# A change to a kernel

A Trainium2 kernel in raw Bass. Each change is traced through the code before it is run; then its result is given, and at the end why.

## The inputs

The reference program's inputs, by name, type and shape:

~~~text
x: float32 [32, 256, 256]
ctx_512: float32 [32, 77, 128]
L0_attn_W_theta: float32 [64, 256]
L0_attn_W_phi: float32 [64, 256]
L0_attn_W_g: float32 [256, 256]
L0_xattn_Wq: float32 [256, 1024]
L0_xattn_Wk: float32 [128, 1024]
L0_xattn_Wv: float32 [128, 1024]
L0_xattn_Wo: float32 [1024, 256]
L0_xattn_bo: float32 [256]
L0_ffn_router_indices: int32 [512, 2]
L0_ffn_routing_weights: float32 [512, 8]
L0_ffn_gate_up_proj: float32 [8, 256, 512]
L0_ffn_gate_up_proj_bias: float32 [8, 512]
L0_ffn_down_proj: float32 [8, 256, 256]
L0_ffn_down_proj_bias: float32 [8, 256]
L1_attn_Wq: float32 [256, 256]
L1_attn_Wk: float32 [256, 256]
L1_attn_Wv: float32 [256, 256]
L1_attn_Wg: float32 [256, 256]
L1_attn_Wgt: float32 [256, 16]
L1_attn_Wo: float32 [256, 256]
L1_xattn_Wq: float32 [256, 256]
L1_xattn_bq: float32 [256]
L1_xattn_Wk: float32 [128, 256]
L1_xattn_bk: float32 [256]
L1_xattn_Wv: float32 [128, 256]
L1_xattn_bv: float32 [256]
L1_ffn_gate_weight: float32 [8, 256]
L1_ffn_ln_gamma: float32 [256]
L1_ffn_ln_beta: float32 [256]
L1_ffn_wi: float32 [8, 256, 1024]
L1_ffn_wo: float32 [8, 1024, 256]
L1_ffn_conf_w1: float32 [128, 256]
L1_ffn_conf_b1: float32 [128]
L1_ffn_conf_w2: float32 [1, 128]
L1_ffn_conf_b2: float32 [1]
L1_ffn_comp_w: float32 [1, 256]
L1_ffn_comp_b: float32 [1]
~~~

## The kernel

This version passes the check below. Parts that the changes do not touch are left out, as marked.

~~~python
from contextlib import ExitStack
import concourse.bass as bass
from concourse import mybir
ALU = mybir.AluOpType
ACT = mybir.ActivationFunctionType
AX = mybir.AxisListType
F32 = mybir.dt.float32
BF16 = mybir.dt.bfloat16
I32 = mybir.dt.int32
P = 128
B, T, D = 32, 256, 256
NT = T // P
KD = D // P
LATENT = 64
def linear_attention(nc, res, ident, x_in, wthT, wphT, wgT, prefetch):
    L2 = 2 * LATENT
    with ExitStack() as ctx:
# ... lines 18 to 21 left out
        def sem(name):
# ... lines 23 to 37 left out
        weights, x_loaded, xn_ready, xT_done, xT_ready, tp_done, tp_ready = map(
            sem, "weights x_loaded xn_ready xT_done xT_ready tp_done tp_ready".split())
        tT_done, tT_ready, u_done, u_ready, v_done, v_ready, out_done, out_added = map(
            sem, "tT_done tT_ready u_done u_ready v_done v_ready out_done out_added".split())
# ... lines 42 to 67 left out
        def _(pe):
# ... lines 69 to 99 left out
            def out_mm(b):
                pe.wait_ge(v_ready, b + 1)
# ... lines 102 to 129 left out
        def _(act):
# ... lines 131 to 140 left out
            def copy_v(b):
                act.wait_ge(v_done, b + 1)
                nc.scalar.activation(v[:], ps_v[:], ACT.Copy, scale=D ** -0.5).then_inc(v_ready, 1)
# ... lines 144 to 182 left out
def cross_attention(nc, res, ident, half, eps, ctxT, ctx_loaded, w, w_loaded):
    H, HD, S = 16, 64, ctxT.shape[2]
# ... lines 185 to 189 left out
    U = len(UNITS)
    with ExitStack() as ctx:
# ... lines 192 to 215 left out
        def sem(name):
            return ctx.enter_context(nc.semaphore("B_" + name))
        stats, stats_seen, aggr, var_eps, rstd_ready, xn_ready, resid_ready, ctx_ready = map(
            sem, "stats stats_seen aggr var_eps rstd_ready xn_ready resid_ready ctx_ready".split())
        s_done, pT_done, av_done, q_done, k_done, v_done, xT_done, w_done = map(
            sem, "s_done pT_done av_done q_done k_done v_done xT_done w_done".split())
        exp_ready, pT_ready, oT_ready, q_ready, k_ready, v_ready, xT_ready = map(
            sem, "exp_ready pT_ready oT_ready q_ready k_ready v_ready xT_ready".split())
        max_ready, sub_ready, sum_ready, inv_ready, prob_ready, res_ready = map(
            sem, "max_ready sub_ready sum_ready inv_ready prob_ready res_ready".split())
# ... lines 226 to 248 left out
        def _(pe):
# ... lines 250 to 301 left out
            def body(b, more):
# ... lines 303 to 340 left out
                if more:
# ... lines 342 to 346 left out
                    pe.wait_ge(v_ready, b * 2 + 3)
                project_out(b, 0, 1)
                if more:
                    pe.wait_ge(sub_ready, b * U + 4)
                    scores(nb, 1)
                    pe.wait_ge(v_ready, b * 2 + 4)
# ... lines 353 to 370 left out
            pe.wait_ge(v_ready, 2)
# ... lines 372 to 375 left out
        def _(act):
# ... lines 377 to 380 left out
            def exponential(b, n):
                act.wait_ge(sub_ready, b * U + n + 1)
                nc.scalar.activation(prob[:, n % 2], prob[:, n % 2], ACT.Exp, scale=HD ** -0.5).then_inc(exp_ready, 1)
# ... lines 384 to 392 left out
            def copy_v(b, c, bank):
                act.wait_ge(v_done, b * 2 + c + 1)
                nc.scalar.activation(v[:, c * 512:(c + 1) * 512], ps_m[bank][0:S], ACT.Copy).then_inc(v_ready, 1)
# ... lines 396 to 442 left out
        def _(dve):
# ... lines 444 to 452 left out
            def norm_apply(b):
# ... lines 454 to 456 left out
                for t in range(NT):
                    last = nc.vector.tensor_scalar(xn[:, t], res[:, b, t], mv[:, t, 0:1], rstd[:, t:t + 1],
                                                   ALU.subtract, ALU.mult)
# ... lines 460 to 469 left out
            def normalise(b, n):
                p = prob[:, n % 2].rearrange("p (h k) -> p h k", k=S)
                dve.wait_ge(exp_ready, b * U + n + 1)
# ... lines 473 to 476 left out
                nc.vector.tensor_tensor(p, p, rinv[:, n].unsqueeze(2).to_broadcast([P, HU, S]), ALU.mult).then_inc(prob_ready, 1)
# ... lines 478 to 512 left out
def expert_ffn(nc, res, ident, half, idx_d, rw_d, wgu_d, bgu_d, wdn_d, bdn_d, prefetch):
# ... lines 514 to 516 left out
    with ExitStack() as ctx:
# ... lines 518 to 545 left out
        def sem(name):
            return ctx.enter_context(nc.semaphore("C_" + name))
        in_loaded, gu_loaded0, gu_loaded1, dn_loaded0, dn_loaded1, step, stats, aggr, var_eps, rstd_ready, xn_ready = map(
            sem, "in_loaded gu_loaded0 gu_loaded1 dn_loaded0 dn_loaded1 step stats aggr var_eps rstd_ready xn_ready".split())
        xT_done, xT_ready, coef_ready, cT_done, cT_ready, bias_done, acc_init = map(
            sem, "xT_done xT_ready coef_ready cT_done cT_ready bias_done acc_init".split())
        h_done, h_read, sig_ready, inter_step, inter_ready, d_done, d_read = map(
            sem, "h_done h_read sig_ready inter_step inter_ready d_done d_read".split())
# ... lines 554 to 584 left out
        def _(pool):
            nc.gpsimd.iota(hits[:, 0].bitcast(I32), [[1, E]], base=0, channel_multiplier=0).then_inc(step, 1)
# ... lines 587 to 656 left out
        def _(dve):
# ... lines 658 to 665 left out
            for t in range(TI):
                last = nc.vector.tensor_scalar(xn[:, t], res[:, t // NT, t % NT], mv[:, t, 0:1], rstd[:, t:t + 1],
                                               ALU.subtract, ALU.mult)
# ... lines 669 to 679 left out
            nc.vector.tensor_tensor(coef[:], hits[:], rw[:], ALU.mult).then_inc(coef_ready, 1)
# ... lines 681 to 686 left out
            def swiglu(e):
# ... lines 688 to 696 left out
                nc.vector.tensor_tensor(up[:], up[:], gate[:], ALU.mult).then_inc(inter_step, 1)
# ... lines 698 to 700 left out
                nc.vector.tensor_tensor(inter[:], up[:], sig[:], ALU.mult).then_inc(inter_ready, 1)
            def accumulate(e):
                for t in range(TI):
# ... lines 704 to 707 left out
                    nc.vector.scalar_tensor_tensor(r, ps_d[t // 2][:, t % 2], coef[:, t, bass.ds(e, 1)], r,
                                                   ALU.mult, ALU.add).then_inc(d_read, 1)
# ... lines 710 to 737 left out
def gated_retention(nc, res, ident, half, eps, w, w_loaded, prefetch):
    H, HD, U = RET_H, RET_D, RET_U
    HT = H // 2
    with ExitStack() as ctx:
# ... lines 742 to 745 left out
        wqk, wvg, wgt, wo, upto, after, head_mask, block_mask, sel, nsel = (w[k] for k in (
            "wqk", "wvg", "wgt", "wo",
            "upto",
            "after",
            "head_mask",
            "block_mask",
# ... lines 752 to 759 left out
        var1_eps = sb("var1_eps", [P, NT])
        r2 = sb("r2", [P, NT])
        rstd = sb("rstd", [P, NT])
        xn = sb("xn", [P, NT, D])
        xT = sb("xT", [P, KD, T])
        qk = sb("qk", [P, NT, 2, D])
        v_raw = sb("v_raw", [P, NT, D])
        g_raw = sb("g_raw", [P, NT, D])
        v = sb("v", [P, NT, H // 2, 3, HD])
        sq = sb("sq", [P, 3, NT, D])
        ssq = sb("ssq", [P, 3, NT])
        msq = sb("msq", [P, 3, NT])
        half6 = sb("half6", [P, 3, NT])
        half32 = sb("half32", [P, NT, H])
        rms = sb("rms", [P, 3, NT])
        za = sb("za", [P, NT, H])
        zm = sb("zm", [P, NT, H])
        ze = sb("ze", [P, NT, H])
        zl = sb("zl", [P, NT, H])
        ld = sb("ld", [P, NT, 4, 32])
        dec = sb("dec", [P, 2, H])
        F = sb("F", [P, NT, P], BF16)
        Fr = sb("Fr", [P, NT, P])
        q2T = sb("q2T", [P, NT, 2, 2, P])
        kT = sb("kT", [P, NT, 2, P])
        qd = sb("qd", [P, D])
        kd = sb("kd", [P, D])
        qdT = sb("qdT", [P, 2, P])
        state = sb("state", [P, 2, P])
        dexp = sb("dexp", [P, 2, HT * P])
        att = sb("att", [P, 2, HT, P])
        oT = sb("oT", [P, 2, T])
        o_raw = sb("o_raw", [P, NT, D])
        osq = sb("osq", [P, NT, H, HD])
        oss = sb("oss", [P, NT, H])
        oms = sb("oms", [P, NT, H])
        orms = sb("orms", [P, NT, H])
        eg = sb("eg", [P, NT, D])
        sg = sb("sg", [P, NT, D])
        y = sb("y", [P, NT, D])
        yT = sb("yT", [P, KD, T])
        ps_e = psum("ps_e", [P, 2, 512])
        ps_s = psum("ps_s", [P, 2, 512])
        ps_f = [psum(f"ps_f{i}", [P, 512]) for i in range(2)]
        ps_c = psum("ps_c", [P, 512])
        ps_oT = psum("ps_oT", [P, 2, T])
        c_bc, c_bcT, c_z = ps_c[:, 0:2 * H], ps_c[:, 64:64 + T], ps_c[:, 384:384 + NT * H]
        def sem(name):
            return ctx.enter_context(nc.semaphore("D_" + name))
        set_ready, stats, seen, aggr, var_eps, rstd_ready, xn_ready, resid_ready = map(
            sem, "set_ready stats seen aggr var_eps rstd_ready xn_ready resid_ready".split())
        xT_done, qk_done, vg_done, z_done, bc_done, bcT_done, qkT_done, qdT_done = map(
            sem, "xT_done qk_done vg_done z_done bc_done bcT_done qkT_done qdT_done".split())
        e_done, s_done, st_done, av_done, o_done, yT_done, w_done = map(
            sem, "e_done s_done st_done av_done o_done yT_done w_done".split())
        xT_ready, qk_raw, vg_raw, ssq_ready, ze_ready, zl_ready, dec_ready, qkT_ready, qdT_ready = map(
# ... lines 816 to 823 stand in the diff
        block = ctx.enter_context(nc.Block())
        def steps(engine, body):
            body(0, prev=False, nxt=True, nxt2=True)
            with engine.Fori(1, B - 2) as b:
                body(b, prev=True, nxt=True, nxt2=True)
            body(B - 2, prev=True, nxt=True, nxt2=False)
            body(B - 1, prev=True, nxt=False, nxt2=False)
        @block.sync
        def _(sp):
            prefetch(sp)
        LOADED = 16 * RET_LOADS
        @block.gpsimd
        def _(pool):
            def norm_scale(b, double):
                pool.wait_ge(aggr, b + 1)
                nc.gpsimd.tensor_tensor(veps[:], mv[:, :, 1], eps[:], ALU.add).then_inc(var_eps, 1)
                pool.wait_ge(var_eps, b + 1)
                if not double:
                    nc.gpsimd.tensor_tensor(rstd[:], veps[:], half[:], ALU.pow).then_inc(rstd_ready, 1)
                    return
                n = (b - 2) * 5
                nc.gpsimd.tensor_tensor(r1[:], veps[:], half[:], ALU.pow).then_inc(norm_step, 1)
                pool.wait_ge(norm_step, n + 1)
                nc.gpsimd.tensor_tensor(r1sq[:], r1[:], r1[:], ALU.mult).then_inc(norm_step, 1)
                pool.wait_ge(norm_step, n + 2)
                nc.gpsimd.tensor_tensor(var1[:], r1sq[:], mv[:, :, 1], ALU.mult).then_inc(norm_step, 1)
                pool.wait_ge(norm_step, n + 3)
                nc.gpsimd.tensor_tensor(var1_eps[:], var1[:], eps[:], ALU.add).then_inc(norm_step, 1)
                pool.wait_ge(norm_step, n + 4)
                nc.gpsimd.tensor_tensor(r2[:], var1_eps[:], half[:], ALU.pow).then_inc(norm_step, 1)
                pool.wait_ge(norm_step, n + 5)
                nc.gpsimd.tensor_tensor(rstd[:], r1[:], r2[:], ALU.mult).then_inc(rstd_ready, 1)
            def keep_residual(b):
                pool.wait_ge(xn_ready, b + 1)
                nc.gpsimd.tensor_copy(res[:, b], xn[:]).then_inc(resid_ready, 1)
            def qkv_scale(b):
                pool.wait_ge(ssq_ready, b * 6 + 6)
                pool.sem_inc(seen)
                nc.gpsimd.tensor_scalar(msq[:], ssq[:], 1.0 / D, 1e-6, ALU.mult, ALU.add).then_inc(msq_ready, 1)
                pool.wait_ge(msq_ready, b + 1)
                nc.gpsimd.tensor_tensor(rms[:], msq[:], half6[:], ALU.pow).then_inc(rms_ready, 1)
            def decayed(b):
                pool.wait_ge(qk_ready, b + 1)
                pool.wait_ge(dec_ready, b + 1)
                for dst, c, w, n in ((qd, 1, 0, 0), (kd, 0, 1, 1)):
                    last = nc.gpsimd.tensor_tensor(dst[:].rearrange("p (h d) -> p h d", d=HD),
                                                   qk[:, c, w].rearrange("p (h d) -> p h d", d=HD),
# ... lines 871 to 880 stand in the diff
                nc.gpsimd.tensor_scalar(oms[:], oss[:], 1.0 / HD, 1e-6, ALU.mult, ALU.add).then_inc(oms_ready, 1)
                pool.wait_ge(oms_ready, b + 1)
# ... lines 883 to 893 stand in the diff
                if nxt:
                    qkv_scale(b + 1)
                causal(b, 3)
                if nxt:
                    pool.wait_ge(st_done, b + 1)
                    decayed(b + 1)
            for i in range(3):
                nc.gpsimd.memset(half6[:, i], -0.5)
            nc.gpsimd.memset(half32[:], -0.5)
            nc.gpsimd.memset(v[:], 0.0)
            nc.gpsimd.memset(ld[:], 0.0).then_inc(set_ready, 1)
            for b in range(2):
                norm_scale(b, False)
                keep_residual(b)
            qkv_scale(0)
            decayed(0)
            steps(pool, body)
            out_scale(B - 1)
        @block.tensor
        def _(pe):
            def transpose_x(b):
                pe.wait_ge(xn_ready, b + 1)
                for k in range(KD):
                    for t in range(NT):
                        last = nc.tensor.transpose(ps_f[0][:, k * T + t * P:k * T + (t + 1) * P],
                                                   xn[:, t, k * P:(k + 1) * P], ident[:])
                last.then_inc(xT_done, 1)
            def project(b, t, w, bank, done):
                for k in range(KD):
                    last = nc.tensor.matmul(ps_f[bank][:], xT[:, k, t * P:(t + 1) * P], w[:, k], start=k == 0, stop=k == KD - 1)
                last.then_inc(done, 1)
            def gates(b):
                for t in range(NT):
                    for k in range(KD):
                        last = nc.tensor.matmul(c_z[:, t * H:(t + 1) * H], xT[:, k, t * P:(t + 1) * P], wgt[:, k],
                                                start=k == 0, stop=k == KD - 1)
                last.then_inc(z_done, 1)
            def running_sums(b):
                pe.wait_ge(ld_ready, b + 1)
                nc.tensor.matmul(c_bc[:, 0:H], upto[:], ld[:, 1, 0, 0:H], start=True, stop=True)
                nc.tensor.matmul(c_bc[:, H:2 * H], after[:], ld[:, 0, 0, 0:H], start=True, stop=True).then_inc(bc_done, 1)
                for c in range(NT):
                    last = nc.tensor.matmul(c_bcT[:, c * P:(c + 1) * P], ld[:, c].rearrange("p s h -> p (s h)"), upto[:],
                                            start=True, stop=True)
                last.then_inc(bcT_done, 1)
            def transpose_qk(b, c, bank):
                pe.wait_ge(qk_ready, b + 1)
                for w in range(2):
                    for hf in range(2):
                        last = nc.tensor.transpose(ps_f[bank][:, (w * 2 + hf) * P:(w * 2 + hf + 1) * P],
                                                   qk[:, c, w, hf * P:(hf + 1) * P], ident[:])
                last.then_inc(qkT_done, 1)
            def transpose_qd(b):
                pe.wait_ge(kqd_ready, b + 1)
                for hf in range(2):
                    last = nc.tensor.transpose(ps_f[1][:, hf * P:(hf + 1) * P], qd[:, hf * P:(hf + 1) * P], ident[:])
                last.then_inc(qdT_done, 1)
            def exponents(b, n):
                c, r = n // 2, n % 2
                for bank in range(2):
                    pl = r * HT + bank * 4
# ... lines 955 to 966 left out
            def values(b, n):
                c, r = n // 2, n % 2
                pe.wait_ge(att_ready, b * U + n + 1)
                for e in range(2):
                    for hf in range(2):
                        for bank in range(2):
                            pair = hf * 4 + 2 * r + bank
                            rows = slice(32 * (2 * hf + bank), 32 * (2 * hf + bank) + 32)
                            last = nc.tensor.matmul(ps_oT[rows, r, c * P:(c + 1) * P],
                                                    v[:, c, pair].rearrange("p a d -> p (a d)")[:, e * HD:e * HD + 32],
                                                    att[:, n % 2, bank * 4 + hf * 2 + e],
                                                    start=n == 0 and e == 0, stop=n == U - 1 and e == 1, skip_group_check=True)
                last.then_inc(av_done, 1)
            def state_update(b):
                for hf in range(2):
                    last = nc.tensor.matmul(ps_f[0][:, hf * P:(hf + 1) * P], kd[:, hf * P:(hf + 1) * P],
                                            v[:, 0, hf * 4:(hf + 1) * 4, 0:3:2], start=True, stop=True)
                last.then_inc(st_done, 1)
            def cross(b):
                pe.wait_ge(state_ready, b + 1)
                for r in range(2):
                    for hf in range(2):
                        nc.tensor.matmul(ps_oT[hf * 64:(hf + 1) * 64, r, P:T], state[:, hf, r * 64:(r + 1) * 64], qdT[:, hf],
                                         start=False, stop=False, skip_group_check=True)
            def transpose_o(b):
                pe.wait_ge(oT_ready, b + 1)
                for t in range(NT):
                    for r in range(2):
                        last = nc.tensor.transpose(ps_f[1][:, t * D + r * P:t * D + (r + 1) * P],
                                                   oT[:, r, t * P:(t + 1) * P], ident[:])
                last.then_inc(o_done, 1)
            def transpose_y(b):
                pe.wait_ge(y_ready, b + 1)
                for k in range(KD):
                    for t in range(NT):
                        last = nc.tensor.transpose(ps_f[0][:, k * T + t * P:k * T + (t + 1) * P],
                                                   y[:, t, k * P:(k + 1) * P], ident[:])
                last.then_inc(yT_done, 1)
            def project_out(b):
                pe.wait_ge(yT_ready, b + 1)
                for t in range(NT):
                    for k in range(KD):
                        last = nc.tensor.matmul(ps_f[0][:, t * D:(t + 1) * D], yT[:, k, t * P:(t + 1) * P], wo[:, k],
                                                start=k == 0, stop=k == KD - 1)
                last.then_inc(w_done, 1)
            def body(b, prev, nxt, nxt2):
                nb = b + 1
                pe.wait_ge(f_ready, b + 1)
                exponents(b, 0)
                pe.wait_ge(qkT_ready, b * 2 + 2)
                products(b, 0)
                if nxt:
                    transpose_x(nb)
                if prev:
                    pe.wait_ge(qdT_ready, b + 1)
                    transpose_o(b - 1)
                pe.wait_ge(exp_ready, b * U + 1)
                exponents(b, 1)
                if nxt:
                    pe.wait_ge(xT_ready, nb + 1)
# ... lines 1027 to 1033 stand in the diff
                    pe.wait_ge(o_ready, b)
                if nxt:
                    project(nb, 1, wqk, 1, qk_done)
                pe.wait_ge(v_ready, b + 1)
                if prev:
                    pe.wait_ge(oT_ready, b)
                values(b, 0)
                pe.wait_ge(exp_ready, b * U + 2)
                exponents(b, 2)
# ... lines 1043 to 1049 stand in the diff
                    pe.wait_ge(qk_raw, b * 2 + 4)
                    project(nb, 1, wvg, 1, vg_done)
                    running_sums(nb)
                if prev:
                    if nxt:
                        pe.wait_ge(vg_raw, b * 2 + 3)
# ... lines 1056 to 1062 stand in the diff
                values(b, 2)
                pe.wait_ge(kqd_ready, b + 1)
                if prev:
                    pe.wait_ge(res_ready, b)
                elif nxt:
                    pe.wait_ge(vg_raw, b * 2 + 3)
                state_update(b)
                if nxt:
                    pe.wait_ge(vg_raw, b * 2 + 4)
                    transpose_qk(nb, 0, 1)
                cross(b)
                values(b, 3)
                if nxt:
                    transpose_qk(nb, 1, 0)
                    pe.wait_ge(qkT_ready, b * 2 + 3)
                    transpose_qd(nb)
            pe.wait_ge(w_loaded, LOADED)
            pe.wait_ge(set_ready, 1)
            transpose_x(0)
            pe.wait_ge(xT_ready, 1)
            project(0, 0, wqk, 0, qk_done)
            project(0, 1, wqk, 1, qk_done)
            pe.wait_ge(qk_raw, 1)
            project(0, 0, wvg, 0, vg_done)
            pe.wait_ge(qk_raw, 2)
            project(0, 1, wvg, 1, vg_done)
            gates(0)
            running_sums(0)
            pe.wait_ge(vg_raw, 2)
            transpose_qk(0, 0, 1)
            transpose_qk(0, 1, 0)
            pe.wait_ge(qkT_ready, 1)
            transpose_qd(0)
            steps(pe, body)
            transpose_o(B - 1)
            transpose_y(B - 1)
            project_out(B - 1)
        @block.scalar
        def _(act):
            def exponential(b, n):
                act.wait_ge(e_done, b * U + n + 1)
                nc.scalar.activation(dexp[:, n % 2], ps_e[:].rearrange("p a n -> p (a n)"), ACT.Exp).then_inc(exp_ready, 1)
            def copy_x(b):
                act.wait_ge(xT_done, b + 1)
                nc.scalar.activation(xT[:].rearrange("p k t -> p (k t)"), ps_f[0][:], ACT.Copy).then_inc(xT_ready, 1)
            def copy_qk(b, t):
                act.wait_ge(qk_done, b * 2 + t + 1)
                nc.scalar.activation(qk[:, t].rearrange("p w d -> p (w d)"), ps_f[t][:], ACT.Copy).then_inc(qk_raw, 1)
            def squares_qk(b, t):
                act.wait_ge(qk_raw, b * 2 + t + 1)
                for w in range(2):
                    nc.scalar.activation(sq[:, w, t], qk[:, t, w], ACT.Square, accum_out=ssq[:, w, t:t + 1]).then_inc(ssq_ready, 1)
            def copy_vg(b, t):
                act.wait_ge(vg_done, b * 2 + t + 1)
                nc.scalar.activation(v_raw[:, t], ps_f[t][:, 0:D], ACT.Copy)
                nc.scalar.activation(g_raw[:, t], ps_f[t][:, D:2 * D], ACT.Copy).then_inc(vg_raw, 1)
            def squares_v(b, t):
                act.wait_ge(vg_raw, b * 2 + t + 1)
                nc.scalar.activation(sq[:, 2, t], v_raw[:, t], ACT.Square, accum_out=ssq[:, 2, t:t + 1]).then_inc(ssq_ready, 1)
            def softplus(b):
                act.wait_ge(z_ready, b + 1)
                nc.scalar.activation(ze[:], za[:], ACT.Exp, scale=-1.0).then_inc(ze_ready, 1)
                act.wait_ge(ze_ready, b + 1)
                nc.scalar.activation(zl[:], ze[:], ACT.Ln, bias=1.0).then_inc(zl_ready, 1)
            def border_decay(b):
                act.wait_ge(bcT_done, b + 1)
                nc.scalar.activation(dec[:].rearrange("p n h -> p (n h)"), c_bc, ACT.Exp).then_inc(dec_ready, 1)
            def copy_qkT(b, c, bank):
                act.wait_ge(qkT_done, b * 2 + c + 1)
                ps = ps_f[bank][:].rearrange("p (w f i) -> p w f i", w=2, f=2)
                for e in range(2):
                    nc.scalar.activation(q2T[:, c, :, e], ps[:, 0], ACT.Copy, scale=head_mask[:, e:e + 1])
                nc.scalar.activation(kT[:, c], ps[:, 1], ACT.Copy).then_inc(qkT_ready, 1)
            def copy_qdT(b):
                act.wait_ge(qdT_done, b + 1)
                nc.scalar.activation(qdT[:].rearrange("p f i -> p (f i)"), ps_f[1][:, 0:2 * P], ACT.Copy).then_inc(qdT_ready, 1)
            def copy_oT(b):
                act.wait_ge(av_done, b * U + U)
                nc.scalar.activation(oT[:], ps_oT[:], ACT.Copy).then_inc(oT_ready, 1)
            def out_squares(b):
                act.wait_ge(o_done, b + 1)
                nc.scalar.activation(osq[:].rearrange("p t h d -> p (t h d)"), ps_f[1][:], ACT.Square).then_inc(osq_ready, 1)
            def copy_o(b):
                nc.scalar.activation(o_raw[:].rearrange("p t d -> p (t d)"), ps_f[1][:], ACT.Copy).then_inc(o_ready, 1)
            def gate_exp(b):
                nc.scalar.activation(eg[:], g_raw[:], ACT.Exp, scale=-1.0).then_inc(eg_ready, 1)
            def copy_y(b):
                act.wait_ge(yT_done, b + 1)
                nc.scalar.activation(yT[:].rearrange("p k t -> p (k t)"), ps_f[0][:], ACT.Copy).then_inc(yT_ready, 1)
            def body(b, prev, nxt, nxt2):
                nb = b + 1
                if prev:
                    copy_oT(b - 1)
                exponential(b, 0)
                if nxt:
                    copy_x(nb)
                if prev:
                    out_squares(b - 1)
                    copy_o(b - 1)
                exponential(b, 1)
                act.wait_ge(vg_raw, b * 2 + 2)
                gate_exp(b)
                if nxt:
                    act.wait_ge(kqd_ready, b + 1)
                    copy_qk(nb, 0)
# ... lines 1168 to 1174 stand in the diff
                    act.wait_ge(sg_ready, b + 1)
                    copy_vg(nb, 0)
                    squares_v(nb, 0)
                    copy_vg(nb, 1)
                    squares_v(nb, 1)
# ... lines 1180 to 1186 stand in the diff
                    copy_qkT(nb, 1, 0)
                    copy_qdT(nb)
            act.wait_ge(w_loaded, LOADED)
            copy_x(0)
            for t in range(NT):
                copy_qk(0, t)
                squares_qk(0, t)
            for t in range(NT):
                copy_vg(0, t)
                squares_v(0, t)
            softplus(0)
            border_decay(0)
            copy_qkT(0, 0, 1)
            copy_qkT(0, 1, 0)
            copy_qdT(0)
            steps(act, body)
            copy_oT(B - 1)
            out_squares(B - 1)
            copy_o(B - 1)
            copy_y(B - 1)
        @block.vector
        def _(dve):
            def norm_stats(b):
                for t in range(NT):
                    last = nc.vector.bn_stats(st[:, t], res[:, b, t])
                last.then_inc(stats, 1)
                dve.wait_ge(stats, b + 1)
                dve.sem_inc(seen)
                for t in range(NT):
                    last = nc.vector.bn_aggr(mv[:, t], st[:, t])
                last.then_inc(aggr, 1)
            def norm_apply(b):
                dve.wait_ge(rstd_ready, b + 1)
                dve.wait_ge(xT_done, b)
                dve.wait_ge(resid_ready, b)
                for t in range(NT):
                    last = nc.vector.tensor_scalar(xn[:, t], res[:, b, t], mv[:, t, 0:1], rstd[:, t:t + 1], ALU.subtract, ALU.mult)
                last.then_inc(xn_ready, 1)
            def scale_qk(b):
                dve.wait_ge(rms_ready, b + 1)
                for t in range(NT):
                    for w in range(2):
                        last = nc.vector.tensor_scalar(qk[:, t, w], qk[:, t, w], rms[:, w, t:t + 1], None, ALU.mult)
                last.then_inc(qk_ready, 1)
            def scale_v(b):
                for t in range(NT):
                    last = nc.vector.tensor_scalar(v[:, t, :, 0:3:2], v_raw[:, t].rearrange("p (a e d) -> p a e d", e=2, d=HD),
                                                   rms[:, 2, t:t + 1], None, ALU.mult)
                last.then_inc(v_ready, 1)
            def gate_parts(b):
                dve.wait_ge(z_done, b + 1)
                nc.vector.tensor_scalar(zm[:].rearrange("p t h -> p (t h)"), c_z, 0.0, None, ALU.min).then_inc(z_step, 1)
                dve.wait_ge(z_step, b + 1)
                nc.vector.scalar_tensor_tensor(za[:].rearrange("p t h -> p (t h)"), c_z, 0.0, zm[:].rearrange("p t h -> p (t h)"),
                                               ALU.max, ALU.subtract).then_inc(z_ready, 1)
            def log_decay(b):
                dve.wait_ge(zl_ready, b + 1)
                dve.wait_ge(z_ready, b + 1)
                for s in (0, 2, 3):
                    last = nc.vector.tensor_tensor(ld[:, :, s, 0:H], zm[:], zl[:], ALU.subtract)
                last.then_inc(ld_ready, 1)
            def split_sums(b):
                f, fr = F[:].rearrange("p c i -> p (c i)"), Fr[:].rearrange("p c i -> p (c i)")
                dve.wait_ge(dec_ready, b + 1)
                dve.wait_ge(bcT_done, b + 1)
                nc.vector.tensor_copy(f, c_bcT).then_inc(f_step, 1)
                dve.wait_ge(f_step, b * 3 + 1)
                nc.vector.tensor_tensor(fr[64:P], c_bcT[64:P], f[64:P], ALU.subtract).then_inc(f_step, 1)
                dve.wait_ge(f_step, b * 3 + 2)
                nc.vector.tensor_copy(f[64:P], fr[64:P]).then_inc(f_step, 1)
# ... lines 1257 to 1266 stand in the diff
                                        block_mask[:].unsqueeze(1).to_broadcast([P, 2, P]), ALU.mult).then_inc(state_ready, 1)
            def out_sums(b):
                dve.wait_ge(osq_ready, b + 1)
                nc.vector.tensor_reduce(oss[:], osq[:], AX.X, ALU.add).then_inc(oss_ready, 1)
            def gated_out(b):
                dve.wait_ge(orms_ready, b + 1)
                dve.wait_ge(o_ready, b + 1)
                dve.wait_ge(yT_done, b)
                nc.vector.tensor_tensor(y[:].rearrange("p t (h d) -> p (t h) d", d=HD),
                                        o_raw[:].rearrange("p t (h d) -> p (t h) d", d=HD),
                                        orms[:].rearrange("p t h -> p (t h)").unsqueeze(2).to_broadcast([P, NT * H, HD]),
                                        ALU.mult).then_inc(y_step, 1)
                dve.wait_ge(y_step, b + 1)
                nc.vector.tensor_tensor(y[:], y[:], sg[:], ALU.mult).then_inc(y_ready, 1)
            def silu_inverse(b):
                dve.wait_ge(eg_ready, b + 1)
                nc.vector.tensor_scalar(eg[:], eg[:], 1.0, None, ALU.add).then_inc(sg_step, 1)
                dve.wait_ge(sg_step, b * 2 + 1)
                nc.vector.reciprocal(eg[:], eg[:]).then_inc(sg_step, 1)
            def silu_gate(b):
                dve.wait_ge(sg_step, b * 2 + 2)
                nc.vector.tensor_tensor(sg[:], g_raw[:], eg[:], ALU.mult).then_inc(sg_ready, 1)
            def add_out(b):
                dve.wait_ge(resid_ready, b + 1)
                dve.wait_ge(w_done, b + 1)
                nc.vector.tensor_tensor(res[:, b], res[:, b], ps_f[0][:].rearrange("p (t d) -> p t d", t=NT), ALU.add)\
                    .then_inc(res_ready, 1)
            def body(b, prev, nxt, nxt2):
                nb = b + 1
                attend(b, 0)
                if prev:
                    out_sums(b - 1)
                if nxt2:
                    norm_stats(b + 2)
                silu_inverse(b)
                attend(b, 1)
                if nxt:
                    gate_parts(nb)
                if prev:
                    gated_out(b - 1)
                    dve.wait_ge(y_ready, b)
                silu_gate(b)
                if nxt:
                    log_decay(nb)
                dve.wait_ge(av_done, b * U + 1)
                attend(b, 2)
                if nxt2:
                    norm_apply(b + 2)
                if nxt:
                    scale_qk(nb)
                dve.wait_ge(av_done, b * U + 2)
                attend(b, 3)
                if prev:
                    add_out(b - 1)
                copy_state(b)
                if nxt:
# ... lines 1323 to 1353 left out
def cross_attention_and_tokens(nc, res, ident, ctxT, w, w_loaded, logits, gammaT, betaT, gateT, x5_d, out):
# ... lines 1355 to 1358 left out
    with ExitStack() as ctx:
# ... lines 1360 to 1363 left out
        def sem(name):
# ... lines 1365 to 1403 left out
        set_ready, bias_ready, stats, seen, aggr, var_eps, rstd_ready, xn_ready, resid_ready, ctx_ready = map(
            sem, "set_ready bias_ready stats seen aggr var_eps rstd_ready xn_ready resid_ready ctx_ready".split())
        xT_done, k_done, kq_done, v_done, s_done, pT_done, o_done, nT_done, l_done = map(
            sem, "xT_done k_done kq_done v_done s_done pT_done o_done nT_done l_done".split())
        xT_ready, k_ready, kq_ready, v_ready, max_ready, exp_ready, pT_ready, inv_ready, res_ready = map(
            sem, "xT_ready k_ready kq_ready v_ready max_ready exp_ready pT_ready inv_ready res_ready".split())
        scale_step, scale_ready, n5_ready, x5_ready, tok_ready, l_ready, x5_out, fin_out = map(
            sem, "scale_step scale_ready n5_ready x5_ready tok_ready l_ready x5_out fin_out".split())
        block = ctx.enter_context(nc.Block())
        def steps(engine, body):
            def parts(b):
                return dict(att=b < B, nxt=b + 1 < B, nxt2=b + 2 < B, sums=1 <= b <= B, x5=2 <= b <= B + 1, tok=b >= 3)
            for b in range(3):
                body(b, **parts(b))
            with engine.Fori(3, B - 2) as b:
                body(b, att=True, nxt=True, nxt2=True, sums=True, x5=True, tok=True)
# ... lines 1420 to 1432 left out
        def _(pool):
# ... lines 1434 to 1441 left out
            def x5_scales(b, n):
                pool.wait_ge(rstd_ready, n + 1)
                nc.gpsimd.tensor_tensor(r2[:], rstd[:, 1], rstd[:, 1], ALU.mult).then_inc(scale_step, 1)
                pool.wait_ge(scale_step, b * 4 + 1)
                nc.gpsimd.tensor_tensor(v5[:], r2[:], mv[:, 1, :, 1], ALU.mult).then_inc(scale_step, 1)
# ... lines 1447 to 1451 left out
                nc.gpsimd.tensor_tensor(scale_n[:], rn[:], rstd[:, 1].unsqueeze(1).to_broadcast([P, 2, NT]), ALU.mult)\
# ... lines 1453 to 1456 left out
            def body(b, att, nxt, nxt2, sums, x5, tok):
# ... lines 1458 to 1477 left out
        def _(pe):
# ... lines 1479 to 1495 left out
            def project_v(b):
                pe.wait_ge(v_ready, b)
# ... lines 1498 to 1507 left out
            def transpose_probs(b):
                pe.wait_ge(exp_ready, b * NT + NT)
# ... lines 1510 to 1512 left out
            def values(b):
                pe.wait_ge(pT_ready, b + 1)
                pe.wait_ge(v_ready, b + 1)
# ... lines 1516 to 1531 left out
            def body(b, att, nxt, nxt2, sums, x5, tok):
                if att:
# ... lines 1534 to 1543 left out
                if att:
# ... lines 1545 to 1549 left out
                if att:
# ... lines 1551 to 1559 left out
        def _(act):
# ... lines 1561 to 1571 left out
            def exponential(b):
                act.wait_ge(max_ready, b + 1)
                for t in range(NT):
                    nc.scalar.activation(prob[:, t], s_out[:, t], ACT.Exp, bias=nmx[:, t:t + 1],
                                         accum_out=rsum[:, t:t + 1]).then_inc(exp_ready, 1)
# ... lines 1577 to 1584 left out
            def body(b, att, nxt, nxt2, sums, x5, tok):
                if nxt:
                    copy_k(b + 1)
                if att:
# ... lines 1589 to 1591 left out
                if att:
# ... lines 1593 to 1602 left out
        def _(dve):
# ... lines 1604 to 1617 left out
            def norm_apply(b):
# ... lines 1619 to 1621 left out
                for t in range(NT):
                    last = nc.vector.tensor_scalar(xn[:, t], res[:, b, t], mv[:, 0, t, 0:1], rstd[:, 0, t:t + 1],
                                                   ALU.subtract, ALU.mult)
# ... lines 1625 to 1628 left out
            def copy_v(b):
                dve.wait_ge(v_done, b + 1)
                nc.vector.tensor_tensor(v[:], ps_v[0:S, 0:D], bv[:], ALU.add).then_inc(v_ready, 1)
            def invert_sums(b):
                dve.wait_ge(exp_ready, b * NT + NT)
                nc.vector.reciprocal(rinv[:], rsum[:]).then_inc(inv_ready, 1)
            def add_out(b):
# ... lines 1636 to 1638 left out
                for t in range(NT):
                    nc.vector.scalar_tensor_tensor(res[:, b, t], ps_o[:, t], rinv[:, t:t + 1], res[:, b, t],
                                                   ALU.mult, ALU.add).then_inc(res_ready, 1)
            def x5_apply(b):
                def scaled(dst, factor):
                    for t in range(NT):
                        last = nc.vector.tensor_scalar(dst[t], res[:, b, t], mv[:, 1, t, 0:1], factor[:, t:t + 1],
                                                       ALU.subtract, ALU.mult)
# ... lines 1647 to 1655 left out
            def body(b, att, nxt, nxt2, sums, x5, tok):
                if att:
# ... lines 1658 to 1668 left out
                if att:
# ... lines 1670 to 1672 left out
                if att:
# ... lines 1674 to 1689 left out
def route(nc, ones, logits, before, table, capacity, xg, prefetch):
# ... lines 1691 to 1694 left out
    with ExitStack() as ctx:
        def sb(name, shape, dt=F32):
            return ctx.enter_context(nc.sbuf_tensor("G_" + name, shape, dt))
        def sem(name):
# ... lines 1699 to 1733 left out
        consts, chain, shifted_ready, expo_ready, onehot_ready, parts_ready, content_ready, counted, match_ready, placed = map(
            sem, "consts chain shifted_ready expo_ready onehot_ready parts_ready content_ready counted match_ready placed".split())
        block = ctx.enter_context(nc.Block())
        @block.gpsimd
        def _(pool):
            nc.gpsimd.iota(no_i[:], [[1, E]], base=0, channel_multiplier=0).then_inc(consts, 1)
            nc.gpsimd.iota(rank_i[:], [[1, capacity]], base=0, channel_multiplier=0).then_inc(consts, 1)
            nc.gpsimd.iota(tile_i[:], [[1, NTILE]], base=0, channel_multiplier=0).then_inc(consts, 1)
            nc.gpsimd.iota(place_i[:], [[0, NTILE]], base=1, channel_multiplier=1).then_inc(consts, 1)
# ... lines 1743 to 1745 left out
            for k in range(PARTS):
                nc.gpsimd.tensor_tensor(content[:, :, k * E:(k + 1) * E], onehot[:],
                                        part[:, k].unsqueeze(2).to_broadcast([P, NTILE, E]), ALU.mult).then_inc(content_ready, 1)
# ... lines 1749 to 1775 left out
        def _(dve):
# ... lines 1777 to 1793 left out
            then(nc.vector.tensor_tensor(is_top[:], logits[:], per_tile(top), ALU.is_ge))
            then(nc.vector.scalar_tensor_tensor(cand[:], is_top[:], -float(E), per_expert(no8), ALU.mult, ALU.add))
# ... lines 1796 to 1800 left out
            then(nc.vector.tensor_scalar(weight[:], prob[:], 0.5, None, ALU.mult))
# ... lines 1802 to 1817 left out
            then(nc.vector.tensor_tensor(ahead[:], ahead[:], onehot[:], ALU.mult))
# ... lines 1819 to 1832 left out
            then(nc.vector.scalar_tensor_tensor(token[:], tile_no, float(P), place1, ALU.mult, ALU.add))
            then(nc.vector.tensor_scalar(empty[:], place1, 0.0, float(NONE), ALU.is_equal, ALU.mult))
# ... lines 1835 to 1837 left out
def moe_ffn(nc, ident, half, gammaT, betaT, table, x5_d, xg, wi, wo, w_in, wi_d, wo_d, out, capacity):
# ... lines 1839 to 1843 left out
    with ExitStack() as ctx:
# ... lines 1845 to 1848 left out
        def sem(name):
# ... lines 1850 to 1863 left out
        gathered0, gathered1, staged, kept, scattered = map(
            sem, "gathered0 gathered1 staged kept scattered".split())
        stats, seen, aggr, var_eps, rstd_ready, ng_ready, xT_done, tok_ready, h_done, h_ready, d_done, sum_ready, fin_ready = map(
            sem, "stats seen aggr var_eps rstd_ready ng_ready xT_done tok_ready h_done h_ready d_done sum_ready fin_ready".split())
# ... lines 1868 to 1987 left out
        def _(dve):
            def norm(src, dst, n, ready):
# ... lines 1990 to 1998 left out
                for t in range(TI):
                    last = nc.vector.tensor_scalar(dst[:, t], src[:, t], mv[:, t, 0:1], rstd[:, t:t + 1], ALU.subtract, ALU.mult)
# ... lines 2001 to 2005 left out
            def after(e, u, n, first):
                for t in range(TI):
                    dve.wait_ge(d_done, e * TI + 2 * (t // 2) + 2)
                    nc.vector.scalar_tensor_tensor(xg[:, u, t], ps_d[t // 2][:, t % 2], slots[:, u, t, 1:2].bitcast(F32), xg[:, u, t],
                                                   ALU.mult, ALU.add).then_inc(sum_ready, 1)
# ... lines 2011 to 2033 left out
def program(nc, i, out):
    with ExitStack() as ctx:
# ... lines 2036 to 2043 left out
        with nc.Block() as block:
            @block.gpsimd
            def _(pool):
# ... lines 2047 to 2050 left out
                nc.gpsimd.affine_select(out=ident[:], in_=ones[:], compare_op=ALU.is_equal, fill=0.0, base=0,
                                        pattern=[[-1, P]], channel_multiplier=1)
# ... lines 2053 to 2060 left out
        before = ctx.enter_context(nc.sbuf_tensor("before", [P, P], F32))
# ... lines 2062 to 2138 left out
~~~

## The check

Each version is built for the chip and then run in the instruction-level simulator with its race detector on. The run must end, and the outputs must be finite and agree with the reference within bounds. A version can fail by a data race, a semaphore race, a deadlock, NaN or inf, wrong values, a read of memory that it has not written, or a refusal by the build. The simulator fills memory that was never written with NaN and refuses most reads of bytes that still belong to an earlier tile. The race detector takes semaphore waits and drains, with what follows from them, as order. Queue order serves between TensorE's matmuls and transposes, except in the row-tile case below; on another engine it does not order a compute instruction's write after an earlier compute instruction's read, whatever the distance. It also counts as data races, when nothing orders them, two engines on one PSUM bank and 32-partition quadrant, reads included; two matmuls from different row tiles of one tiling mode into one bank and quadrant; and two Pool instructions in which different Q7 cores both read or both write the same 16 partitions, the cores being counted from each operand's start partition. A wait on an engine's compute instruction covers its earlier compute instructions. Most reads of SBUF or PSUM bytes last written under another tensor's name are refused, padding included.

## Change 1, to the kernel above

~~~diff
--- before.py
+++ after.py
@@ -816,8 +816,8 @@
             sem, "xT_ready qk_raw vg_raw ssq_ready ze_ready zl_ready dec_ready qkT_ready qdT_ready".split())
         exp_ready, oT_ready, osq_ready, o_ready, eg_ready, yT_ready, norm_step = map(
             sem, "exp_ready oT_ready osq_ready o_ready eg_ready yT_ready norm_step".split())
-        z_step, z_ready, ld_ready, f_step, f_ready, qk_ready, v_ready, att_raw, state_ready, oss_ready = map(
-            sem, "z_step z_ready ld_ready f_step f_ready qk_ready v_ready att_raw state_ready oss_ready".split())
+        z_step, z_ready, ld_ready, f_step, f_ready, qk_ready, v_ready, mask_ready, state_ready, oss_ready = map(
+            sem, "z_step z_ready ld_ready f_step f_ready qk_ready v_ready mask_ready state_ready oss_ready".split())
         y_step, y_ready, sg_step, sg_ready, res_ready = map(sem, "y_step y_ready sg_step sg_ready res_ready".split())
         msq_ready, rms_ready, kqd_ready, att_ready, oms_ready, orms_ready = map(
             sem, "msq_ready rms_ready kqd_ready att_ready oms_ready orms_ready".split())
@@ -871,10 +871,11 @@
                                                    dec[:, n].unsqueeze(2).to_broadcast([P, H, HD]), ALU.mult)
                 last.then_inc(kqd_ready, 1)
             def causal(b, n):
-                pool.wait_ge(att_raw, b * U + n + 1)
+                decay = dexp[:, n % 2].rearrange("p (h i) -> p h i", h=HT)
+                pool.wait_ge(exp_ready, b * U + n + 1)
                 pool.sem_inc(seen)
-                nc.gpsimd.affine_select(out=att[:, n % 2], in_=att[:, n % 2], compare_op=ALU.is_ge, fill=0.0, base=0,
-                                        pattern=[[0, HT], [1, P]], channel_multiplier=-1).then_inc(att_ready, 1)
+                nc.gpsimd.affine_select(out=decay, in_=decay, compare_op=ALU.is_ge, fill=0.0, base=0,
+                                        pattern=[[0, HT], [1, P]], channel_multiplier=-1).then_inc(mask_ready, 1)
             def out_scale(b):
                 pool.wait_ge(oss_ready, b + 1)
                 pool.sem_inc(seen)
@@ -883,11 +884,11 @@
                 nc.gpsimd.tensor_tensor(orms[:], oms[:], half32[:], ALU.pow).then_inc(orms_ready, 1)
             def body(b, prev, nxt, nxt2):
                 causal(b, 0)
+                causal(b, 1)
                 if prev:
                     out_scale(b - 1)
                 if nxt2:
                     norm_scale(b + 2, True)
-                causal(b, 1)
                 if nxt2:
                     keep_residual(b + 2)
                 causal(b, 2)
@@ -1027,7 +1028,7 @@
                     project(nb, 0, wqk, 0, qk_done)
                     pe.wait_ge(dec_ready, b + 1)
                     gates(nb)
-                pe.wait_ge(att_raw, b * U + 1)
+                pe.wait_ge(att_ready, b * U + 1)
                 products(b, 1)
                 pe.wait_ge(qdT_ready, b + 1)
                 if prev:
@@ -1043,7 +1044,7 @@
                 if nxt:
                     pe.wait_ge(qk_raw, b * 2 + 3)
                     project(nb, 0, wvg, 0, vg_done)
-                pe.wait_ge(att_raw, b * U + 2)
+                pe.wait_ge(att_ready, b * U + 2)
                 products(b, 2)
                 values(b, 1)
                 if nxt:
@@ -1056,7 +1057,7 @@
                     transpose_y(b - 1)
                 pe.wait_ge(exp_ready, b * U + 3)
                 exponents(b, 3)
-                pe.wait_ge(att_raw, b * U + 3)
+                pe.wait_ge(att_ready, b * U + 3)
                 products(b, 3)
                 if prev:
                     project_out(b - 1)
@@ -1168,7 +1169,7 @@
                     squares_qk(nb, 0)
                     copy_qk(nb, 1)
                     softplus(nb)
-                act.wait_ge(att_raw, b * U + 1)
+                act.wait_ge(att_ready, b * U + 1)
                 exponential(b, 2)
                 if nxt:
                     squares_qk(nb, 1)
@@ -1180,7 +1181,7 @@
                     border_decay(nb)
                 if prev:
                     copy_y(b - 1)
-                act.wait_ge(att_raw, b * U + 2)
+                act.wait_ge(att_ready, b * U + 2)
                 exponential(b, 3)
                 if nxt:
                     copy_qkT(nb, 0, 1)
@@ -1257,10 +1258,10 @@
                 dve.wait_ge(f_step, b * 3 + 3)
                 nc.vector.tensor_tensor(f[96:P], fr[96:P], f[96:P], ALU.subtract).then_inc(f_ready, 1)
             def attend(b, n):
-                dve.wait_ge(exp_ready, b * U + n + 1)
+                dve.wait_ge(mask_ready, b * U + n + 1)
                 dve.wait_ge(s_done, b * U + n + 1)
                 nc.vector.tensor_tensor(att[:, n % 2].rearrange("p h i -> p (h i)"), ps_s[:].rearrange("p a n -> p (a n)"),
-                                        dexp[:, n % 2], ALU.mult).then_inc(att_raw, 1)
+                                        dexp[:, n % 2], ALU.mult).then_inc(att_ready, 1)
             def copy_state(b):
                 dve.wait_ge(st_done, b + 1)
                 nc.vector.tensor_tensor(state[:], ps_f[0][:, 0:2 * P].rearrange("p (f n) -> p f n", f=2),
~~~

### Trace

1. The hunks in order.
 - Semaphores: `att_raw` goes and `mask_ready` comes.
 - Pool `causal`: now waits `exp_ready`, masks `dexp[:, n % 2]` in place and increments `mask_ready`. It used to mask `att[:, n % 2]`.
 - Pool `body`: `causal(b, 1)` moves ahead of `out_scale` and `norm_scale`.
 - PE `body`: three waits before `products(b, 1)`, `products(b, 2)` and `products(b, 3)` go from `att_raw` to `att_ready` (bank pair `ps_s`).
 - ScalarE `body`: the waits before `exponential(b, 2)` and `exponential(b, 3)` go to `att_ready` (buffer `dexp`).
 - DVE `attend`: waits `mask_ready` instead of `exp_ready`, and now increments `att_ready`.

2. Names. Is any `att_raw` still used? Every printed use is in a removed line. `mask_ready` has one incrementer, `causal`, and one waiter, `attend`. `att_ready` now has one incrementer, `attend`. `values(b, n)` still waits `att_ready, b * U + n + 1`, which now means that the masked product is in `att`. Each count rises by one per n, so the numbers agree.

3. The new Pool operand. `dexp` is `[P, 2, HT * P]` in SBUF through `sb`, and the view `p (h i) -> p h i` with h=HT gives `[P, HT, P]`, the shape of `att[:, n % 2]`. GpSimd cannot touch PSUM, as the Trainium skill's PSUM page states, and no PSUM operand appears here. `attend` multiplies flat by flat, so element (h, i) of `dexp` meets element (h, i) of `att`. The mask keeps i >= p on either side. Zero times a finite `ps_s` is zero, so the value is the intended one.

4. Can `exponential(b, 2)` overwrite `dexp[:, 0]` while Pool or DVE uses it? It waits `att_ready, b * U + 1`, incremented by `attend(b, 0)`, which itself waited `mask_ready, b * U + 1`. Both users are finished, and n=3 goes the same way. `exponential(b, 0)` of a later trip follows `copy_oT(b - 1)`, whose wait `av_done, b * U + U` (with b-1 for b) comes after every `values` of trip b-1, hence after every `attend` there. Ordered.

5. Can `attend` overwrite `att` under PE? Before n=2 and n=3 the DVE waits `av_done` for `b * U + 1` and `b * U + 2`. For n=0 and n=1 it waits `s_done` of a `products` that PE issues after `values(b - 1, 3)`, and a wait on a compute instruction covers its engine's earlier compute instructions. The bank pair `ps_s` is rewritten only after `att_ready`, which `attend` raises on reading it. These accesses are closed.

6. Does the moved `causal(b, 1)` block Pool? It needs `exp_ready, b * U + 2`, so `exponents(b, 1)` on PE and then `exponential(b, 1)` on ScalarE. PE reaches `exponents(b, 1)` after `transpose_x(nb)`, `transpose_o(b - 1)` and `exp_ready, b * U + 1`. ScalarE passes `copy_x(nb)`, `out_squares(b - 1)` and `copy_o(b - 1)`. None of these needs `out_scale(b - 1)` or `norm_scale(b + 2)`: the `xn_ready` that `transpose_x(nb)` awaits comes from an earlier trip or the start. So `causal(b, 1)` gets through.

7. Does `causal(b, 2)` get through? The Pool order is `causal(b, 0)`, `causal(b, 1)`, `out_scale`, `norm_scale(b + 2, True)`, `keep_residual(b + 2)`, `causal(b, 2)`. `keep_residual` starts with `pool.wait_ge(xn_ready, b + 1)`, so for argument b+2 it needs `xn_ready` at b+3. That increment is the `last.then_inc(xn_ready, 1)` of `norm_apply(b + 2)`, once per call. On DVE the order is `attend(b, 2)` and only then `if nxt2: norm_apply(b + 2)`.

8. Trip b=0 by hand. Pool's start runs `norm_scale` and `keep_residual` for 0 and 1, matching `xn_ready` at 1 and 2. In `body(0, prev=False, nxt=True, nxt2=True)` Pool masks n=0 and n=1 (`mask_ready` 2). `norm_scale(2, True)` waits `aggr, 3`, which DVE gives in `norm_stats(2)` after `attend(0, 0)`. That passes, with `rstd_ready` reaching 3. Then `keep_residual(2)` waits `xn_ready >= 3`.

9. DVE in the same trip passes `attend(0, 0)`, `norm_stats(2)`, `silu_inverse(0)`, `attend(0, 1)`, `gate_parts(1)`, `silu_gate(0)`, `log_decay(1)` and `av_done >= 1`. It then enters `attend(0, 2)`, whose new first line `dve.wait_ge(mask_ready, b * U + n + 1)` asks for 3. The third `mask_ready` is `causal(0, 2)`, behind `keep_residual(2)` on Pool. `norm_apply(2)`, which would bring `xn_ready` to 3, is behind `attend(0, 2)` on DVE.

10. Can anything else break the circle? The DVE lines before its `body` calls are left out, but an additional `norm_apply` there would have to be of tile 2, which needs `rstd_ready, 3`, and that Pool raises only inside trip 0, after `aggr, 3` from `norm_stats(2)` in DVE's own `body`. No other printed line increments D's `xn_ready` or `mask_ready`. In the earlier code `attend(b, 2)` waited only `exp_ready`, so DVE reached `norm_apply` without Pool's `causal(b, 2)`; the change put that dependence in.

11. Remaining places. `causal(b, 3)` after `qkv_scale(b + 1)` awaits `ssq_ready` from ScalarE's squares, which lie before or after `exponential(b, 3)` in lines partly left out; it is never reached. Races in steps 4 and 5 are closed, so nothing is met ahead of the stall.

12. Forecast: the kernel should stop in the first trip of the retention stage, Pool at `xn_ready >= 3` and DVE at `mask_ready >= 3`, each needing the other, on every schedule. The names, shapes and buffer reuse hold up, so a hang is the failure to expect.

Verdict before the run: it deadlocks (chance of passing: 3 in 100).

### Result

The version deadlocked.

~~~text
DeadlockException: Deadlock detected!
simulate(): machine quiescent with 48 timeline(s) still parked — deadlock:
  core 0 I-1752: parked on SemWait { wait: SyncWait { sync_type: semaphore, id: 181, ant_name: Some("D_xn_ready"), wait_mode: sem_ge_imm, wait_value: Some(3), wait_reg: None }, receive_overhead_ns: 35 }
  core 0 I-2056: parked on SemWait { wait: SyncWait { sync_type: semaphore, id: 232, ant_name: Some("D_att_ready"), wait_mode: sem_ge_imm, wait_value: Some(3), wait_reg: None }, receive_overhead_ns: 29 }
  core 0 I-2701: parked on SemWait { wait: SyncWait { sync_type: semaphore, id: 189, ant_name: Some("D_qkT_done"), wait_mode: sem_ge_imm, wait_value: Some(3), wait_reg: None }, receive_overhead_ns: 8 }
[cut]
~~~

## Trying a fix

Steps 7 to 10 found this circle. `D_xn_ready` at 3 is Pool in `keep_residual(2)`; `D_att_ready` at 3 is PE before `products(0, 3)`; `D_qkT_done` at 3 is ScalarE in `copy_qkT(1, 0, 1)`. DVE's `mask_ready` wait is not shown; the message is cut. Pool must mask n=2 first.

~~~diff
--- before.py
+++ after.py
@@ -890,7 +890,7 @@
                 if nxt2:
                     norm_scale(b + 2, True)
+                causal(b, 2)
                 if nxt2:
                     keep_residual(b + 2)
-                causal(b, 2)
                 if nxt:
                     qkv_scale(b + 1)
~~~

`causal(b, 2)` needs only `exp_ready`, so `attend(b, 2)` and `norm_apply(b + 2)` follow and free `keep_residual(b + 2)`. `scale_qk(nb)` still finds its `rms_ready`, since `qkv_scale` waits for squares ahead of `exponential(b, 3)`. No count changes, and `resid_ready` still guards `xn`. The risk is an ordering that Pool drew from its old `att_raw` waits; `aggr` and `oss_ready` appear to supply it. Left-out lines leave some doubt. Chance of passing: 88 in 100.

The patched version passed the check.

The run confirms that the reordered Pool `body` ends the stall and that no race appears in the simulator; the patched version was not run on a chip. The patch cures the fault and adds no needless order: `keep_residual(b + 2)` had to follow `attend(b, 2)` anyway, through `xn_ready`. All of the change stays. The pass does not single out `aggr` and `oss_ready` as what replaces the old `att_raw` waits. The printed lines show no second place to mend.

## Why change 1 failed

The deciding rule is the code's: each engine meets its waits in program order, so a step that another engine awaits must not stand behind a wait that the other engine can satisfy only after that step. Before the change `attend` waited for `exp_ready` and `s_done`, so DVE reached `norm_apply(2)` without Pool's `causal(0, 2)`. A chip would hang too: the Trainium skill's page on debugging hangs names an unsatisfiable set of semaphore waits as a usual cause (not run).

The trace in hindsight. The forecast was right. Steps 7 to 9 decided it. Step 11 is false in "which lie before or after `exponential(b, 3)` in lines partly left out": all six increments of `ssq_ready` for `nb` are printed before `exponential(b, 3)`, two each from `squares_qk(nb, 0)` and `squares_qk(nb, 1)`, and one each from `squares_v(nb, 0)` and `squares_v(nb, 1)`. Step 10 met DVE's left-out opening lines and closed the doubt from printed waits, and the run agrees. Its "waited only `exp_ready`" is false as worded: `attend` also waited `s_done`, which the change left in place, but neither wait needs `causal(b, 2)`, so the conclusion stands. The patched version's pass settles in the simulator the buffer reuse of steps 4 and 5.

To carry over. When a consumer is made to wait on another engine's new intermediate step, check whether any wait standing ahead of that step on its engine needs something the consumer's engine issues after the new wait; here `keep_residual(b + 2)` stood ahead of `causal(b, 2)`.
